# A change to a kernel

A Trainium2 kernel in raw Bass. Each change is traced through the code before it is run; then its result is given, and at the end why.

## The inputs

From the reference program:

~~~python
kernel_name = 'mk_conv_attn_hybrid_d2_conv_nchw128_6d66e5'
~~~

The reference program's inputs, by name, type and shape:

~~~text
x: float32 [8, 128, 56, 56]
L0_conv_offset_w: float32 [18, 128, 3, 3]
L0_conv_offset_b: float32 [18]
L0_conv_conv_w: float32 [128, 128, 3, 3]
L1_attn_Wq: float32 [128, 128]
L1_attn_Wk: float32 [128, 128]
L1_attn_Wv: float32 [128, 128]
L1_ffn_gate_w: float32 [64, 128]
L1_ffn_gate_b: float32 [64]
L1_ffn_weight1: float32 [64, 129, 512]
L1_ffn_weight2: float32 [64, 513, 128]
~~~

## The kernel

This version passes the check below. Parts that the changes do not touch are left out, as marked.

~~~python
from contextlib import ExitStack
import numpy as np
import concourse.bass as bass
from concourse import mybir
F32 = mybir.dt.float32
I32 = mybir.dt.int32
U32 = mybir.dt.uint32
ALU = mybir.AluOpType
ACT = mybir.ActivationFunctionType
AXX = mybir.AxisListType.X
P = 128
B, C, H, W = 8, 128, 56, 56
N = H * W
TILES = -(-N // P)
NP = TILES * P
# ... lines 16 to 18 left out
TAPS = 9
E = 64
TOP = 8
HID = 512
SCALE = float(C) ** -0.5
GROUPS = 32
CHUNK = 512
PER = CHUNK // P
GPI = -(-TILES // PER)
ROWS_OFF = 8
OFF_CHUNKS = H // ROWS_OFF
OFF_W = ROWS_OFF * W
OFF_COLS = 32
TURN = 2 * OFF_W // P
XW = 64
# ... lines 34 to 40 stand in the diff
ROWS_STEP = 6
SLOTS = 32
T1_GROUPS = 4
LAG_S, LAG_V, LAG_T = 6, 7, 8
EXPERTS, WSLOTS = 4, 4
WHALF = EXPERTS * HID
NEG = -3.0e38
EPS = 1e-5
RSQRT_GUESS = float(0x5f3759df)
MIDDLE = 1664
END = ALL + 16
MISC = (
    (0, "E", "vals", -1, 5), (0, "M", "query", -1, 5), (0, "L", "keys", -1, 6),
    (1, "E", "vals", -1, 6), (1, "M", "query", -1, 6),
    (2, "L", "turn_xf", -1, 4),
    (3, "E", "logit", -1, 4), (3, "F", "gstat", 1, 0),
    (4, "L", "keys", 0, 0),
    (5, "E", "vals", 0, 0), (5, "M", "chunk", 1, 0), (5, "L", "query", 0, 0),
    (6, "M", "chunk", 1, 1), (6, "L", "turn_xf", -1, 5),
    (7, "E", "logit", -1, 5), (7, "F", "turn", 1, 0), (7, "M", "chunk", 1, 2), (7, "L", "turn_xf", -1, 6),
    (8, "E", "logit", -1, 6), (8, "M", "chunk", 1, 3), (8, "L", "keys", 0, 1),
    (9, "E", "vals", 0, 1), (9, "F", "turn", 1, 1), (9, "M", "chunk", 1, 4), (9, "L", "query", 0, 1),
    (10, "M", "chunk", 1, 5),
    (11, "F", "turn", 1, 2), (11, "M", "chunk", 1, 6),
    (12, "E", "pm", -1, 0), (12, "F", "turn", 1, 3), (12, "M", "pm", -1, 1), (12, "L", "keys", 0, 2),
    (13, "E", "vals", 0, 2), (13, "F", "pm", -1, 2), (13, "M", "query", 0, 2), (13, "L", "pm", -1, 3),
    (14, "M", "pooled", -1, 0), (14, "L", "turn_xf", 0, 0),
    (15, "E", "logit", 0, 0), (15, "L", "turn_xf", 0, 1),
    (16, "E", "logit", 0, 1), (16, "L", "keys", 0, 3),
    (17, "E", "vals", 0, 3), (17, "M", "query", 0, 3),
    (19, "L", "turn_xf", 0, 2),
    (20, "E", "logit", 0, 2), (20, "L", "keys", 0, 4),
    (21, "E", "vals", 0, 4), (21, "M", "query", 0, 4),
    (23, "L", "turn_xf", 0, 3),
    (24, "E", "logit", 0, 3), (24, "L", "keys", 0, 5),
)
MISC_BY_DVE = ("gstat", "turn", "pooled")
# ... lines 78 to 81 left out
HALF_IMAGE = 4 * OFF_W
FIRST_ORDER = (("rows", 0), ("rows", 1), ("rows", 2), ("chunk", 0), ("rows", 3), ("rows", 4), ("chunk", 1), ("turn", 0),
               ("rows", 5), ("rows", 6), ("setup", 0), ("chunk", 2), ("chunk", 3), ("turn", 1), ("chunk", 4),
               ("chunk", 5), ("turn", 2), ("chunk", 6), ("turn", 3))
LOAD_STEP = 15
def misc_at(step, place):
    b, s = divmod(step, TILES)
    return [(what, b + d, n) for t, at, what, d, n in MISC if t == s and at == place and 0 <= b + d < B]
def misc_order():
    order = [("gstat", 0, 0)]
    for c in range(OFF_CHUNKS):
        order.append(("chunk", 0, c))
        if c % 2 or c == OFF_CHUNKS - 1:
            order.append(("turn", 0, c // 2))
    for step in range(END):
        for place in "EFML":
            order += [u for u in misc_at(step, place) if u[0] not in ("gstat", "chunk", "turn") or u[1] > 0]
    return order
MISC_ORDER = misc_order()
MISC_AT = {u: k for k, u in enumerate(MISC_ORDER)}
assert len(MISC_AT) == len(MISC_ORDER)
def misc_count(use):
    mine = use[0] in MISC_BY_DVE
    return sum((u[0] in MISC_BY_DVE) == mine for u in MISC_ORDER[:MISC_AT[use] + 1])
MISC_COUNT = {u: misc_count(u) for u in MISC_ORDER}
def chunks_of(i):
    total = (i + 1) * P
    return [(k, min(CHUNK, total - k)) for k in range(0, total, CHUNK)]
def chunks_in(t):
    return len(chunks_of(t % TILES)) if 0 <= t < ALL else 0
CHUNKS_BEFORE = [0]
for _t in range(ALL):
    CHUNKS_BEFORE.append(CHUNKS_BEFORE[-1] + chunks_in(_t))
def rows_of(step):
    b, s = divmod(step, TILES)
    n = s - ROWS_STEP
    return [(b + 1, n)] if b + 1 < B and 0 <= n < ROW_GROUPS else []
# ... lines 119 to 140 stand in the diff
    return min(PER, TILES - PER * g)
def image_of(t):
    return divmod(t, TILES)
def t1_slot(t):
    b, i = image_of(t)
    return (GPI * b + i // PER) % T1_GROUPS * PER + i % PER
class Waits:
    def __init__(self, eng):
        self.eng, self.seen = eng, {}
    def __call__(self, sem, n):
# ... lines 151 to 155 left out
        self.after, self.sem, self.n = after, sem, 0
# ... lines 157 to 160 left out
def hybrid_kernel(nc, x_cm, x_tok, off_w, off_b, conv_w, wq, wk, wv, gate_w, gate_b, w1, w2,
                  c_base, c_ident, c_mask, c_group, c_sel, out):
    pair_table = [nc.dram_tensor(f"pair_table{r}", (PLANE, C), F32, kind="Internal").ap() for r in range(2)]
    t2_dram = nc.dram_tensor("t2_dram", (B, P, TILES, C), F32, kind="Internal").ap()
    pm_dram = nc.dram_tensor("pm_dram", (B, E, NP), F32, kind="Internal").ap()
    pooled_dram = nc.dram_tensor("pooled_dram", (B, E, C), F32, kind="Internal").ap()
    rz_dram = nc.dram_tensor("rz_dram", (B, E, 1), F32, kind="Internal").ap()
    o_dram = nc.dram_tensor("o_dram", (B, E, C), F32, kind="Internal").ap()
    with ExitStack() as ctx:
        b1_t = ctx.enter_context(nc.sbuf_tensor("b1_t", [P, E, 4], F32))
        b2 = ctx.enter_context(nc.sbuf_tensor("b2", [P, C], F32))
        ident = ctx.enter_context(nc.sbuf_tensor("ident", [P, P], F32))
        shared = ctx.enter_context(nc.sbuf_tensor("shared", [P, WSLOTS * 2 * WHALF], F32))
        w_in = [[ctx.enter_context(nc.semaphore(f"w{which}_in{r}")) for r in range(WSLOTS)] for which in (1, 2)]
        first_part(nc, x_cm, x_tok, off_w, off_b, conv_w, wq, wk, wv, gate_w, gate_b, w1, w2, b1_t, b2, ident, shared, w_in,
                   c_base, c_ident, c_mask, c_group, c_sel, pair_table, t2_dram, pm_dram, pooled_dram, rz_dram)
        second_part(nc, w1, w2, b1_t, b2, ident, shared, w_in, t2_dram, pm_dram, pooled_dram, rz_dram, o_dram, out)
def expert_slots(shared):
    halves = [shared[:, h * WHALF:(h + 1) * WHALF] for h in range(2 * WSLOTS)]
    return ([h.rearrange("p (e h) -> p e h", e=EXPERTS) for h in halves[0::2]],
            [h.rearrange("p (e j o) -> p e j o", e=EXPERTS, o=C) for h in halves[1::2]])
def load_experts(sp, k, which, w1, w2, shared, w_in):
    r, at = k % WSLOTS, slice(k * EXPERTS, (k + 1) * EXPERTS)
    w1s, w2s = expert_slots(shared)
    if which == 1:
        sp.dma_start(w1s[r], w1[at, 0:C, :].rearrange("e c h -> c e h")).then_inc(w_in[0][r], 16)
# ... lines 187 to 189 left out
def first_part(nc, x_cm, x_tok, off_w, off_b, conv_w, wq, wk, wv, gate_w, gate_b, w1, w2, b1_t, b2, ident, shared, w_in,
               c_base, c_ident, c_mask, c_group, c_sel, pair_table, t2_dram, pm_dram, pooled_dram, rz_dram):
    with ExitStack() as ctx:
        def sb(name, shape, dt=F32):
            return ctx.enter_context(nc.sbuf_tensor(name, shape, dt))
        def psum(name):
            return ctx.enter_context(nc.psum_tensor(name, [P, 512], F32))
        def sem(name):
            return ctx.enter_context(nc.semaphore(name))
        mask = sb("mask", [P, CHUNK + P])
        group = sb("group", [P, P])
# ... lines 201 to 203 left out
        offw_t = sb("offw_t", [P, TAPS, OFF_COLS])
        sel = sb("sel", [P, 18])
        convw_t = sb("convw_t", [P, TAPS, P])
        wv_t = sb("wv_t", [P, P])
        wqk = sb("wqk", [P, P])
        gate_t = sb("gate_t", [P, E])
        xpad = shared[:, 0:HP * XW]
        offs = sb("offs", [P, 2 * OFF_W])
        pos_all = sb("pos", [P, TILES, 18])
        bn_x = offs[:, 0:OFF_CHUNKS * 6].rearrange("p (a k) -> p a k", k=6)
        mv_x = sb("mv_x", [P, 2])
        gstat = sb("gstat", [P, 4])
# ... lines 216 to 220 left out
        g_cols = TAPS * 2 * C
# ... lines 222 to 224 left out
        rows_out = [sb(f"rows_out{r}", [P, ROW_GROUP, C]) for r in range(2)]
        t1 = sb("t1", [P, T1_GROUPS * PER, C])
# ... lines 227 to 230 left out
        vals = sb("vals", [P, SLOTS, P])
        qt = [sb(f"qt{r}", [P, CHUNK]) for r in range(2)]
        prob = sb("prob", [P, 2 * NP])
# ... lines 234 to 237 left out
        prob_t = [sb(f"prob_t{r}", [P, CHUNK]) for r in range(3)]
        t2 = [sb(f"t2_{r}", [P, PER, C]) for r in range(2)]
        xf = sb("xf", [P, SLOTS, C])
        xf_t = sb("xf_t", [P, CHUNK])
        logit = sb("logit", [E, NP])
        lmax = sb("lmax", [E, 1])
        zsum = sb("zsum", [E, 1])
        rz = sb("rz", [E, 1])
        top = sb("top", [E, TOP])
        pooled = sb("pooled", [E, C])
        middle = prob[:, MIDDLE:MIDDLE + N]
        rest = middle[0:E, :]
        pm_tok = middle[:, 0:TILES * E].rearrange("p (t e) -> p t e", e=E)
        qf, qi, tmp, fx1, eq, om, a = (
            middle[:, TILES * (E + a * TAPS):TILES * (E + z * TAPS)].rearrange("p (t k) -> p t k", t=TILES)
            for a, z in ((0, 2), (2, 4), (4, 6), (2, 3), (3, 4), (4, 5), (5, 6)))
        qi = qi.bitcast(I32)
        raw_off = xf[0:18, 0:TAPS, :].rearrange("p s c -> p (s c)")
        raw_conv = xf[:, TAPS:2 * TAPS, :].rearrange("p s c -> p (s c)")
        first_image = keys[:, 0:N]
# ... lines 258 to 264 stand in the diff
        setup_mm, setup_ev = sem("setup_mm"), sem("setup_ev")
        x_in = sem("x_in")
        first_in = [sem(f"first_in{h}") for h in range(2)]
        rows_stored = [sem(f"rows_stored{r}") for r in range(2)]
        gathered = [sem(f"gathered{r}") for r in range(RING)]
        xt_in = [sem(f"xt_in{r}") for r in range(T1_GROUPS)]
        t2_out = [sem(f"t2_out{r}") for r in range(2)]
        pm_out, rz_out, pooled_out = sem("pm_out"), sem("rz_out"), sem("pooled_out")
        stats_done, affine_done, normalised, indexed = (
            sem("stats_done"), sem("affine_done"), sem("normalised"), sem("indexed"))
        indexed_early = sem("indexed_early")
        rows_tp, rows_ev = sem("rows_tp"), sem("rows_ev")
# ... lines 277 to 281 left out
        misc_mm, misc_ev_a, misc_ev_d = sem("misc_mm"), sem("misc_ev_a"), sem("misc_ev_d")
        lmax_done, lexp_done, rz_done, chosen = sem("lmax_done"), sem("lexp_done"), sem("rz_done"), sem("chosen")
        dve_link = sem("dve_link")
        def filled(after, use):
            after(misc_mm, MISC_AT[use] + 1)
        def emptied(after, use):
            after(misc_ev_d if use[0] in MISC_BY_DVE else misc_ev_a, MISC_COUNT[use])
        def prob_at(t, k0, w):
            start = 0 if t % 2 == 0 else 2 * NP - (t % TILES + 1) * P
            return prob[:, start + k0:start + k0 + w]
        def ring_bank(use):
            return bank_r[RING_AT[use] % BANKS]
        def key_chunk(b, k0, w):
            at = slot(b, k0 // P) * P
            return keys[:, at:at + w]
        block = ctx.enter_context(nc.Block())
        @block.sync
        def _(sp):
# ... lines 300 to 303 left out
            def store_rows(k, n):
                at = ROW_GROUPS * k + n
                after(rows_ev, at + 1)
# ... lines 307 to 309 left out
            for dst, src in ((ident[:], c_ident), (raw_off, off_w.rearrange("o c a k -> o (c a k)")),
                             (group[:], c_group)):
                sp.dma_start(dst, src).then_inc(const_in, 16)
            for dst, src in ((sel[:], c_sel), (off_bias[:], off_b.unsqueeze(0).broadcast_to([P, 18])),
                             (base[:], c_base.rearrange("p (t k) -> p t k", k=18)),
                             (raw_conv, conv_w.rearrange("o c a k -> o (c a k)")),
                             (vals[:, 0, :], wq), (vals[:, 1, :], wk), (vals[:, 2, :], wv),
                             (vals[0:E, 3, :], gate_w), (mask[:], c_mask),
# ... lines 318 to 323 left out
            def load_tokens(k):
# ... lines 325 to 330 left out
                at, row = k % T1_GROUPS * PER, b * N + gr * CHUNK
                if group_size(gr) == PER:
                    sp.dma_start(t1[:, at:at + PER, :], x_tok[row:row + CHUNK].rearrange("(t p) c -> p t c", p=P))\
# ... lines 334 to 336 left out
            for n in range(ROW_GROUPS):
# ... lines 338 to 340 left out
            for dst, src in ((b1_t[:], w1[:, C, :].rearrange("e (p j) -> p e j", j=4)),
                             (b2[0:E, :], w2[:, HID, :]), (b2[E:, :], w2[:, HID, :])):
                sp.dma_start(dst, src).then_inc(late_in, 16)
            filled(after, ("chunk", 0, OFF_CHUNKS - 1))
            load_image(1)
            for step in range(END):
# ... lines 347 to 363 left out
                if s == LOAD_STEP and b + 2 < B:
                    filled(after, ("chunk", b + 1, OFF_CHUNKS - 1))
                    after(rows_ev, ROW_GROUPS * (b + 2))
                    load_image(b + 2)
                if 0 <= b - 1 < B:
                    if s == LCHOSEN + 1:
                        after(chosen, b)
                        sp.dma_start(pm_dram[b - 1], logit[:]).then_inc(pm_out, 16)
                        sp.dma_start(rz_dram[b - 1], rz[:]).then_inc(rz_out, 16)
                    if s == POOLED_OUT:
                        emptied(after, ("pooled", b - 1, 0))
                        sp.dma_start(pooled_dram[b - 1], pooled[:]).then_inc(pooled_out, 16)
                if step == (B - 2) * TILES + 16:
                    filled(after, ("chunk", B - 1, OFF_CHUNKS - 1))
                    after(rows_ev, ROW_GROUPS * B)
# ... lines 379 to 391 left out
        def _(pool):
            after = Waits(pool)
            pool.memset(xpad[:], 0.0).then_inc(zeroed, 1)
            pool.memset(prob[:, 0:C], 0.0).then_inc(zeroed, 1)
            pool.memset(offw_t[:], 0.0).then_inc(zeroed, 1)
            pool.memset(offs[:], 0.0).then_inc(zeroed, 1)
            pool.memset(t1[:], 0.0).then_inc(zeroed, 1)
            pool.memset(logit[:], 0.0).then_inc(zeroed, 1)
            after(border_in, 16 * 8)
            for t in range(ALL):
# ... lines 402 to 406 left out
                for r in range(2):
                    after(rows_stored[r], 32 * len(range(r, ROW_GROUPS * (b + 1), 2)))
# ... lines 409 to 415 left out
        def _(act):
            after = Waits(act)
            def normalise(k):
# ... lines 419 to 421 left out
                act.activation(inner, given, ACT.Identity, bias=nb[:, 0:1], scale=rs[:, 0:1]).then_inc(normalised, 1)
            def scale_first(t, p):
# ... lines 424 to 429 left out
                for n in range(3 * p, 3 * p + 3):
                    first = g[t % RING][:, n, 0:C]
                    last = act.activation(first, first, ACT.Copy, scale=wa[:, b % 2, i * TAPS + n:i * TAPS + n + 1])
                last.then_inc(scaled, 1)
            def keep_samples(t, p):
                after(smp_tp, PIECES * t + p + 1)
                act.activation(smp_t[p][:], ring_bank(("smp", t, p))[:, 0:3 * P], ACT.Copy).then_inc(smp_ev, 1)
            def keep_rows(k, n):
                at = ROW_GROUPS * k + n
                after(rows_tp, at + 1)
                after(rows_stored[at % 2], 32 * (at // 2))
                act.activation(rows_out[at % 2][:], ring_bank(("rows", k, n))[:].rearrange("p (i c) -> p i c", c=C),
                               ACT.Copy).then_inc(rows_ev, 1)
            def keep_prob(t, c):
                w = chunks_of(t % TILES)[c][1]
                q = CHUNKS_BEFORE[t] + c
                after(prob_tp, q + 1)
                act.activation(prob_t[q % 3][:, 0:w], ring_bank(("prob", t, c))[:, 0:w], ACT.Copy)\
                   .then_inc(prob_ev, 1)
            def keep_misc(use):
                what, b, n = use
                if what in MISC_BY_DVE:
# ... lines 452 to 484 stand in the diff
                act.dma_start(first_image[:, at:min(at + HALF_IMAGE, N)], x_cm[0][:, at:min(at + HALF_IMAGE, N)])\
                   .then_inc(first_in[h], 16)
            after(zeroed, 6)
            after(setup_mm, 1)
            act.activation(offw_t[:, :, 0:18], bank_r[3][:, 0:TAPS * 18].rearrange("p (t k) -> p t k", k=18),
                           ACT.Copy).then_inc(setup_ev, 1)
            normalise(0)
            for what, n in FIRST_ORDER:
                if what == "rows":
                    keep_rows(0, n)
# ... lines 495 to 506 stand in the diff
                scale_first(0, p)
            for step in range(END):
                b, s = image_of(step)
                v = step - LAG_V
                if 0 <= v < ALL:
                    r = v % 2
                    after(max_done, v + 1)
                    after(t2_done, v - 1)
                    row = prob_at(v, 0, (v % TILES + 1) * P)
                    act.activation(row, row, ACT.Exp, bias=nmax[r][:, 0:1], accum_out=total[r][:, 0:1])\
# ... lines 517 to 520 left out
                for use in misc_at(step, "E"):
# ... lines 522 to 524 left out
                for use in misc_at(step, "F"):
                    keep_misc(use)
                if s == LEXP and 0 <= b - 1 < B:
                    after(lmax_done, b)
                    act.activation(logit[:, 0:N], logit[:, 0:N], ACT.Exp, bias=lmax[:, 0:1],
# ... lines 530 to 538 left out
                for c in inner_rounds(step):
                    if c + 1 < chunks_in(v):
                        keep_prob(v, c + 1)
                    if c == 1:
                        for use in misc_at(step, "M"):
# ... lines 544 to 548 left out
                for use in misc_at(step, "L"):
# ... lines 550 to 553 left out
        def _(dve):
            after = Waits(dve)
            link = Link(after, dve_link)
            def rsqrt(var, n):
                v0, v1, z, s, h = (ln[:, k, 0:n] for k in range(5))
                dve.tensor_scalar(v1, var, EPS, (8.0 / 3.0) ** 2, ALU.add, ALU.mult)
                link(dve.tensor_scalar(v0, var, EPS, (8.0 / 3.0) ** 4, ALU.add, ALU.mult))
                link(dve.tensor_scalar(z.bitcast(I32), v0.bitcast(I32), -0.5, RSQRT_GUESS, ALU.mult, ALU.add))
                for v in (v0, v1):
                    link(dve.tensor_tensor(s, z, z, ALU.mult))
                    link(dve.tensor_tensor(h, s, v, ALU.mult))
                    link(dve.scalar_tensor_tensor(s, h, 10.0 / 3.0, h, ALU.subtract, ALU.mult))
                    link(dve.scalar_tensor_tensor(z, s, 5.0, z, ALU.add, ALU.mult))
                return z
            def image_stats(k, chunks):
                if k:
                    after(x_in, 16 * k)
                for c in chunks:
# ... lines 572 to 574 left out
                    last = dve.bn_stats(bn_x[:, c, :], xpad[:, at:at + ROWS_OFF * XW] if k else
                                        first_image[:, c * OFF_W:(c + 1) * OFF_W])
                if c == OFF_CHUNKS - 1:
                    link(last)
                    link(dve.bn_aggr(mv_x[:], bn_x[:].rearrange("p a k -> p (a k)")))
                    squares = dve.scalar_tensor_tensor(mv_x[:, 1:2], mv_x[:, 0:1], mv_x[:, 0:1], mv_x[:, 1:2],
                                                       ALU.mult, ALU.add)
                    if k == 0:
                        link(squares)
                        squares = dve.tensor_scalar(mv_x[:], mv_x[:], W / XW, None, ALU.mult)
                    squares.then_inc(stats_done, 1)
            def affine(k):
                mean, sq, var = gstat[:, 0:1], gstat[:, 1:2], gstat[:, 2:3]
                emptied(after, ("gstat", k, 0))
                link(dve.scalar_tensor_tensor(gstat[:, 3:4], mean, mean, sq, ALU.mult, ALU.subtract))
                link(dve.tensor_scalar(var, gstat[:, 3:4], -1.0, None, ALU.mult))
                y = rsqrt(var, 1)
                dve.tensor_copy(rs[:], y)
                dve.scalar_tensor_tensor(nb[:], mean, -1.0, y, ALU.mult, ALU.mult)\
# ... lines 594 to 599 left out
            def index_cells(k, tiles):
                pos, q, cell = views(tiles)[0:3]
                emptied(after, ("turn", k, 0 if tiles == EARLY_TILES else 3))
# ... lines 603 to 613 left out
            def index_weights(k, tiles):
                fy, fx = views(tiles)[4:6]
                o, e, f, d = om[:, tiles, :], eq[:, tiles, :], fx1[:, tiles, :], a[:, tiles, :]
                dve.tensor_scalar(o, fy, -1.0, 1.0, ALU.mult, ALU.add)
                link(dve.tensor_tensor(d, fy, e, ALU.mult))
                link(dve.tensor_tensor(f, o, fx, ALU.mult))
                link(dve.tensor_tensor(table_of(wb, k, tiles), d, f, ALU.add))
                link(dve.tensor_tensor(o, o, e, ALU.mult))
            def index_first(k, tiles):
                fy, fx = views(tiles)[4:6]
                o, e, f, d = om[:, tiles, :], eq[:, tiles, :], fx1[:, tiles, :], a[:, tiles, :]
                link(dve.tensor_scalar(d, fx, -1.0, 1.0, ALU.mult, ALU.add))
                link(dve.tensor_tensor(d, d, fy, ALU.mult))
                link(dve.tensor_scalar(f, e, -1.0, 1.0, ALU.mult, ALU.add))
                link(dve.tensor_tensor(d, d, f, ALU.mult))
                link(dve.tensor_tensor(table_of(wa, k, tiles), d, o, ALU.add))
            def index_rows(k, tiles):
                qy, qx = views(tiles)[6:8]
                e, d = eq[:, tiles, :], a[:, tiles, :]
                link(dve.scalar_tensor_tensor(d, qx, 2.0, e, ALU.mult, ALU.subtract))
                link(dve.tensor_scalar(d, d, 1.0, None, ALU.add))
                dve.scalar_tensor_tensor(table_of(idx, k, tiles), qy, float(BLOCK), d, ALU.mult, ALU.add)\
# ... lines 636 to 642 left out
            def add_second(t, p):
# ... lines 644 to 647 left out
                for n in range(3 * p, 3 * p + 3):
                    first = g[t % RING][:, n, 0:C]
                    last = dve.scalar_tensor_tensor(first, g[t % RING][:, n, C:],
                                                    wb[:, b % 2, i * TAPS + n:i * TAPS + n + 1], first,
                                                    ALU.mult, ALU.add)
                last.then_inc(sampled, 1)
            def keep_scores(t, c):
                k0, w = chunks_of(t % TILES)[c]
                q = CHUNKS_BEFORE[t] + c
                after(scored, q + 1)
                m = mask[:, CHUNK + P - w:] if c == chunks_in(t) - 1 else mask[:, 0:w]
                dve.tensor_tensor_reduce(prob_at(t, k0, w), ring_bank(("score", t, c))[:, 0:w], m, 1.0, NEG, ALU.add, ALU.max,
                                         cmax[t % 2][:, c:c + 1]).then_inc(score_ev, 1)
            def keep_misc(use):
                what, b, n = use
                if what not in MISC_BY_DVE:
# ... lines 664 to 679 stand in the diff
            keep_misc(("gstat", 0, 0))
            affine(0)
            after(weights_in, 16 * 10)
            keep_misc(("turn", 0, 0))
            index(0, EARLY_TILES)
            for j in range(1, 4):
                keep_misc(("turn", 0, j))
            index(0, slice(TURN, TILES))
            for p in range(PIECES):
                add_second(0, p)
            for step in range(END):
                b, s = image_of(step)
                ts, v, t = step - LAG_S, step - LAG_V, step - LAG_T
                if 0 <= t < ALL:
# ... lines 694 to 699 left out
                    dve.scalar_tensor_tensor(t2[k % 2][:, j, :], attn_ps, inv_total[:, 0:1], t1[:, t1_slot(t), :],
                                             ALU.mult, ALU.add).then_inc(t2_done, 1)
# ... lines 702 to 707 left out
                if 0 <= n < ALL and (n % TILES % PER == PER - 1 or n % TILES == TILES - 1):
                    nb_, i = image_of(n)
                    m = i % PER + 1
                    at, first = t1_slot(n - m + 1), slot(nb_, i - m + 1)
# ... lines 712 to 714 left out
                    for j in range(m):
                        dve.tensor_scalar(vals[:, first + j, :], t1[:, at + j, :], mv_a[:, at + j, 0:1], y[:, j:j + 1],
                                          ALU.subtract, ALU.mult).then_inc(xn_done, 1)
                if 0 <= t < ALL and (t % TILES % PER == PER - 1 or t % TILES == TILES - 1):
                    tb, i = image_of(t)
                    m, k = i % PER + 1, GPI * tb + i // PER
                    at, first = k % 2 * PER, slot(tb, i - m + 1)
                    after(stats_b, t + 1)
                    if tb >= 1 and i >= PER:
                        filled(after, ("pooled", tb - 1, 0))
                    elif tb >= 2:
                        filled(after, ("pooled", tb - 2, 0))
                    y = rsqrt(mv_b[:, at:at + m, 1], m)
                    for j in range(m):
                        dve.tensor_scalar(xf[:, first + j, :], t2[k % 2][:, j, :], mv_b[:, at + j, 0:1], y[:, j:j + 1],
                                          ALU.subtract, ALU.mult).then_inc(xf_done, 1)
                for use in misc_at(step, "E") + misc_at(step, "F"):
                    keep_misc(use)
                if step < ALL:
# ... lines 734 to 736 left out
                    dve.tensor_tensor(row, ring_bank(("conv", step, 0))[:, 0:P], row, ALU.add).then_inc(t1_done, 1)
# ... lines 738 to 753 left out
                for use in misc_at(step, "M") + misc_at(step, "L"):
                    keep_misc(use)
                if b + 1 < B:
                    if s == STATS_A:
                        image_stats(b + 1, range(0, 4))
                    if s == STATS_B:
                        image_stats(b + 1, range(4, OFF_CHUNKS))
# ... lines 761 to 772 left out
                if 0 <= b - 1 < B:
                    if s == LMAX:
                        emptied(after, ("logit", b - 1, GPI - 1))
                        dve.tensor_reduce(lmax[:, 0:1], logit[:, 0:N], AXX, ALU.max, negate=True).then_inc(lmax_done, 1)
                    if s == LTOP:
                        after(lexp_done, b)
                        after(rz_out, 16 * (b - 1))
                        dve.reciprocal(rz[:], zsum[:]).then_inc(rz_done, 1)
                        link(dve.max(top[:], logit[:, 0:N]))
                    if s == LREPLACE:
                        link(dve.match_replace(rest, top[:], logit[:, 0:N], 0.0))
                    if s == LCHOSEN:
                        dve.tensor_tensor(logit[:, 0:N], logit[:, 0:N], rest, ALU.subtract).then_inc(chosen, 1)
# ... lines 786 to 795 stand in the diff
                    what, t, n = RING_ORDER[k - BANKS]
                    if what == "smp":
                        after(smp_ev, PIECES * t + n + 1)
                    elif what == "rows":
                        after(rows_ev, ROW_GROUPS * t + n + 1)
                    elif what == "score":
# ... lines 802 to 807 stand in the diff
                after(normalised, k + 1)
                free_ring(("rows", k, n))
                for i in range(ROW_GROUP):
                    at = (1 + 2 * (ROW_GROUP * n + i)) * XW
                    last = pe.transpose(ring_bank(("rows", k, n))[:, i * P:(i + 1) * P], xpad[:, at:at + 2 * XW], ident[:])
# ... lines 813 to 864 stand in the diff
            for n in range(TAPS):
                last = pe.transpose(bank_r[3][:, n * 18:(n + 1) * 18],
                                    raw_off.rearrange("o (c t) -> o c t", t=TAPS)[:, :, n], ident[0:18, 0:18])
            last.then_inc(setup_mm, 1)
            fill_misc(("gstat", 0, 0))
            after(zeroed, 6)
            after(setup_ev, 1)
            for what, k in FIRST_ORDER:
                if what == "rows":
# ... lines 874 to 886 stand in the diff
                    fill_misc((what, 0, k))
            after(setup_ev, 7)
            for step in range(END):
                ts, v = step - LAG_S, step - LAG_V
                b, i = image_of(step)
                def turn_samples(p):
                    use = ("smp", step, p)
                    bank = ring_bank(use)
                    after(sampled, PIECES * step + p + 1)
                    free_ring(use)
                    for n in range(3):
                        last = pe.transpose(bank[:, n * P:(n + 1) * P], g[step % RING][:, 3 * p + n, 0:C], ident[:])
                    last.then_inc(smp_tp, 1)
                def products(p):
                    after(smp_ev, PIECES * step + p + 1)
                    if p == 0:
                        free_ring(("conv", step, 0))
                    for n in range(3 * p, 3 * p + 3):
                        last = pe.matmul(ring_bank(("conv", step, 0))[:, 0:P], smp_t[p][:, n % 3 * P:(n % 3 + 1) * P], convw_t[:, n, :],
# ... lines 906 to 908 left out
                def scores(c):
                    tb, ti = image_of(ts)
                    k0, w = chunks_of(ti)[c]
                    emptied(after, ("query", tb, ti // PER))
                    free_ring(("score", ts, c))
                    k, at = GPI * tb + ti // PER, ti % PER * P
                    pe.matmul(ring_bank(("score", ts, c))[:, 0:w], qt[k % 2][:, at:at + P], key_chunk(tb, k0, w),
                              start=True, stop=True).then_inc(scored, 1)
                def turn_prob(c):
                    use = ("prob", v, c)
                    k0, w = chunks_of(v % TILES)[c]
                    after(exp_done, v + 1)
                    free_ring(use)
                    for n in range(w // P):
                        last = pe.transpose(ring_bank(use)[:, n * P:(n + 1) * P], prob_at(v, k0 + n * P, P), ident[:])
                    last.then_inc(prob_tp, 1)
                def attend(c):
# ... lines 926 to 929 left out
                    if c == 0:
                        emptied(after, ("vals", tb, ti // PER))
                        after(t2_done, v)
                    for n in range(w // P):
                        at = k0 // P + n
                        last = pe.matmul(attn_ps, prob_t[q % 3][:, n * P:(n + 1) * P], vals[:, slot(tb, at), :],
# ... lines 936 to 943 left out
                for use in misc_at(step, "E"):
# ... lines 945 to 950 left out
                for use in misc_at(step, "F"):
# ... lines 952 to 959 left out
                for c in rounds:
# ... lines 961 to 966 left out
                    if c == 1:
                        for use in misc_at(step, "M"):
# ... lines 969 to 971 left out
                for use in misc_at(step, "L"):
                    fill_misc(use)
def second_part(nc, w1, w2, b1_t, b2, ident, shared, w_in, t2_dram, pm_dram, pooled_dram, rz_dram, o_dram, out):
# ... lines 975 to 979 left out
    PAIRS = B // 2
    CH = [(k, min(CHUNK, N - k)) for k in range(0, N, CHUNK)]
    UNITS = len(CH)
    HALF = UNITS // 2
    HALVES = ((0, HALF * CHUNK), (HALF * CHUNK, N))
# ... lines 985 to 988 left out
    with ExitStack() as ctx:
        def sb(name, shape):
            return ctx.enter_context(nc.sbuf_tensor(name, shape, F32))
        def psum(name):
            return ctx.enter_context(nc.psum_tensor(name, [P, 512], F32))
        def sem(name):
            return ctx.enter_context(nc.semaphore(name))
        res = sb("res", [P, B, N])
        w1s, w2s = expert_slots(shared)
        stage = [sb(f"stage{r}", [P, NP - HALF * CHUNK]) for r in range(STAGES)]
        pl = sb("pl", [P, 4, C])
        pooled_t = sb("pooled_t", [P, E, COLS])
        rz = sb("rz_all", [P, PAIRS])
# ... lines 1002 to 1004 left out
        ysb = [sb(f"ysb{r}", [P, C]) for r in range(2)]
        o_all = w1s[0].rearrange("p g h -> p (g h)")[:, 0:PAIRS * C].rearrange("p (a c) -> p a c", c=C)
        out_w = w1s[1].rearrange("p g h -> p (g h)")[:, 0:PAIRS * C].rearrange("p (a c) -> p a c", c=C)
        bank_h = [psum(f"bank_h{r}") for r in range(2)]
        bank_x = [psum(f"bank_x{r}") for r in range(2)]
        bank_y = [psum(f"bank_y{r}") for r in range(2)]
        bank_q = [psum(f"bank_q{r}") for r in range(2)]
        bank_r = bank_q + bank_h + bank_x + bank_y
# ... lines 1013 to 1029 left out
        def _(pool):
# ... lines 1031 to 1033 left out
            for k in range(TURN_PIECES):
# ... lines 1035 to 1038 left out
                pool.dma_start(stage[k % STAGES][:, 0:(n1 - n0) * C].rearrange("p (t c) -> p t c", c=C),
# ... lines 1040 to 1053 left out
        def _(sp):
            sp.dma_start(pl[:], pooled_dram.rearrange("b e c -> (b e) c").rearrange("(a p) c -> p a c", p=P))\
              .then_inc(small_in, 16)
            for h in range(2):
                sp.dma_start(rz[E * h:E * (h + 1), :], rz_dram.rearrange("(p h) e a -> h e (p a)", h=2)[h],
# ... lines 1059 to 1067 left out
        def _(act):
            act.wait_ge(padded, 3)
            act.wait_ge(pooled_tp, 1)
            act.activation(pooled_t[:, :, 0:B].rearrange("p e b -> p b e"),
                           bank_q[0][:].rearrange("p (b e) -> p b e", b=B), ACT.Copy).then_inc(pooled_ev, 1)
# ... lines 1073 to 1082 left out
            def keep_turned(units):
                for n in units:
                    if n % 2:
# ... lines 1086 to 1088 left out
                        act.activation(res[:, b, k0:k0 + w], bank_q[1][:, 0:w], ACT.Copy).then_inc(res_a, 1)
            for k in range(ROUNDS + 3):
                if k < ROUNDS:
# ... lines 1092 to 1094 left out
                    act.activation(hsb[k % 2][:], bank_h[k % 2][:], ACT.Copy).then_inc(first_ev, 1)
# ... lines 1096 to 1113 left out
        def _(dve):
# ... lines 1115 to 1121 left out
            for k in range(ROUNDS + 2):
# ... lines 1123 to 1136 left out
                if y >= 0:
# ... lines 1138 to 1140 left out
                    dve.tensor_copy(ysb[y % 2][:], bank_y[y % 2][:, 0:C]).then_inc(y_ev, 1)
            dve.wait_ge(small_in, 48)
            dve.wait_ge(o_in, 32)
            dve.tensor_tensor(o_all, o_all, b2[:].unsqueeze(1).broadcast_to([P, PAIRS, C]), ALU.add)\
               .then_inc(o_biased, 1)
            dve.wait_ge(o_biased, 1)
            dve.tensor_tensor(out_w, o_all, rz[:].unsqueeze(2).broadcast_to([P, PAIRS, C]), ALU.mult)\
# ... lines 1148 to 1150 left out
            for n in range(B * UNITS):
# ... lines 1152 to 1156 left out
                dve.tensor_tensor(piece, bank_r[n % 8][:, 0:w], piece, ALU.add).then_inc(added, 1)
        @block.tensor
        def _(pe):
            pe.wait_ge(small_in, 48)
            for a in range(4):
                last = pe.transpose(bank_q[0][:, a * P:(a + 1) * P], pl[:, a, :], ident[:])
            last.then_inc(pooled_tp, 1)
            pe.wait_ge(pooled_ev, 1)
            def first(k):
# ... lines 1166 to 1172 left out
            def turn(k):
# ... lines 1174 to 1176 left out
                for j in range(J):
                    last = pe.transpose(bank_x[k % 2][:, j * P:(j + 1) * P],
                                        hsb[k % 2][:].rearrange("p (q j) -> p j q", j=J)[:, j, :], ident[:])
                last.then_inc(turned, 1)
            def second(k):
# ... lines 1182 to 1185 left out
                for j in range(J):
                    for g in range(G):
                        last = pe.matmul(bank_y[k % 2][COLS * g:COLS * (g + 1), 0:C], act_h[k % 2][:, j, g, :],
                                         w2s[k % WSLOTS][:, g, j, :], start=(j == 0), stop=(j == J - 1))
                last.then_inc(second_mm, 1)
            def turn_tokens(units):
                for n in units:
# ... lines 1193 to 1198 left out
                    for at in range(0, w, P):
                        m = min(P, w - at)
                        c0 = k0 + at - (HALF * CHUNK if j >= HALF else 0)
                        last = pe.transpose(bank_q[n % 2][:, at:at + m], stage[piece % STAGES][0:m, c0:c0 + C],
                                            ident[0:m, 0:m])
                    last.then_inc(res_tp, 1)
            for k in range(ROUNDS + 2):
                if k < ROUNDS:
                    first(k)
# ... lines 1208 to 1216 left out
            for n in range(B * UNITS):
# ... lines 1218 to 1221 left out
                c0 = k0 - (HALF * CHUNK if j >= HALF else 0)
# ... lines 1223 to 1225 left out
                pe.matmul(bank_r[n % 8][:, 0:w], out_w[E * h:E * (h + 1), p, :],
# ... lines 1227 to 1230 left out
def shape_constants():
# ... lines 1232 to 1237 left out
    mask = np.zeros((P, CHUNK + P), np.float32)
    mask[:, CHUNK:] = np.where(np.arange(P)[None, :] > np.arange(P)[:, None], NEG, 0.0)
    of = np.arange(P) // (C // GROUPS)
    sel = (np.arange(P)[:, None] % OFF_COLS == np.arange(18)[None, :]).astype(np.float32)
    return [base.reshape(P, TILES * 18).astype(np.float32), np.eye(P, dtype=np.float32), mask,
            ((of[:, None] == of[None, :]) * (GROUPS / C * XW / W)).astype(np.float32), sel]
def kernel(**inputs):
# ... lines 1245 to 1248 left out
    given = [x.reshape(B, C, N), np.ascontiguousarray(x.transpose(0, 2, 3, 1)).reshape(B * N, C)]
# ... lines 1250 to 1254 left out
    args.append(nc.dram_tensor("out_dram", (B, C, N), F32, kind="ExternalOutput").ap())
    hybrid_kernel(nc, *args)
    r = run_bass_kernel_spmd(nc, [arrays], core_ids=[0])
    return r.results[0]["out_dram"].reshape(B, C, H, W)
~~~

## The check

Each version is built for the chip and then run in the instruction-level simulator with its race detector on. The run must end, and the outputs must be finite and agree with the reference within bounds. A version can fail by a data race, a semaphore race, a deadlock, NaN or inf, wrong values, a read of memory that it has not written, or a refusal by the build. The simulator fills memory that was never written with NaN and refuses most reads of bytes that still belong to an earlier tile.

## Change 1, to the kernel above

~~~diff
--- before.py
+++ after.py
@@ -34,7 +34,7 @@
 BLOCK = 2 * XW
 PLANE = HP * BLOCK
 RING = 5
-BANKS = 6
+BANKS = 7
 PIECES = 3
 ROW_GROUP = 4
 ROW_GROUPS = H // (2 * ROW_GROUP)
@@ -119,22 +119,29 @@
 def inner_rounds(step):
     return range(1, max(chunks_in(step - LAG_V), chunks_in(step - LAG_S) - 2, 2))
 def ring_order():
-    order = [("rows", 0, n) for n in range(ROW_GROUPS)]
+    order = [("gstat", 0, 0)]
+    for what, n in FIRST_ORDER:
+        order += [("setup", 0, r) for r in range(3)] if what == "setup" else [(what, 0, n)]
     for step in range(END):
         ts, v = step - LAG_S, step - LAG_V
         if step < ALL:
             order += [("smp", step, p) for p in range(PIECES)]
         order += [("score", ts, c) for c in range(min(chunks_in(ts), 3))]
+        order += misc_at(step, "E")
         order += [("rows", *k) for k in rows_of(step)]
         if step < ALL:
             order.append(("conv", step, 0))
+        order += misc_at(step, "F")
         order += [("prob", v, c) for c in range(min(chunks_in(v), 2))]
         for c in inner_rounds(step):
             order += [("prob", v, c + 1)] if c + 1 < chunks_in(v) else []
             order += [("score", ts, c + 2)] if c + 2 < chunks_in(ts) else []
+            order += misc_at(step, "M") if c == 1 else []
+        order += misc_at(step, "L")
     return order
 RING_ORDER = ring_order()
 RING_AT = {u: k for k, u in enumerate(RING_ORDER)}
+assert len(RING_AT) == len(RING_ORDER)
 def slot(b, i):
     return ((GPI * b + i // PER) * PER + i % PER) % SLOTS
 def group_size(g):
@@ -258,7 +265,7 @@
         zero = prob[0:XW, 0:C]
         cells = [t.rearrange("(q j) c -> q j c", j=2) for t in pair_table]
         bank_r = [psum(f"bank_r{r}") for r in range(BANKS)]
-        bank_o, bank_misc = psum("bank_o"), psum("bank_misc")
+        bank_o = psum("bank_o")
         attn_ps = bank_o[:, 0:P]
         const_in, weights_in, late_in = sem("const_in"), sem("weights_in"), sem("late_in")
         zeroed, border_in = sem("zeroed"), sem("border_in")
@@ -452,33 +459,33 @@
                     return
                 filled(after, use)
                 if what == "chunk":
-                    last = act.activation(offs[:, n % 2 * OFF_W:(n % 2 + 1) * OFF_W], bank_misc[:, 0:OFF_W], ACT.Copy)
+                    last = act.activation(offs[:, n % 2 * OFF_W:(n % 2 + 1) * OFF_W], ring_bank(use)[:, 0:OFF_W], ACT.Copy)
                 elif what == "keys":
                     w = group_size(n) * P
                     after(scored, CHUNKS_BEFORE[max(b if n else b - 1, 0) * TILES])
-                    last = act.activation(key_chunk(b, n * CHUNK, w), bank_misc[:, 0:w], ACT.Copy)
+                    last = act.activation(key_chunk(b, n * CHUNK, w), ring_bank(use)[:, 0:w], ACT.Copy)
                 elif what == "vals":
                     at, m = slot(b, n * PER), group_size(n)
                     last = act.activation(vals[:, at:at + m, :],
-                                          bank_misc[:, 0:m * P].rearrange("p (t c) -> p t c", c=P), ACT.Copy)
+                                          ring_bank(use)[:, 0:m * P].rearrange("p (t c) -> p t c", c=P), ACT.Copy)
                 elif what == "query":
                     w, k = group_size(n) * P, GPI * b + n
                     if k >= 2:
                         pb, pg = divmod(k - 2, GPI)
                         after(scored, CHUNKS_BEFORE[pb * TILES + pg * PER + group_size(pg)])
-                    last = act.activation(qt[k % 2][:, 0:w], bank_misc[:, 0:w], ACT.Copy)
+                    last = act.activation(qt[k % 2][:, 0:w], ring_bank(use)[:, 0:w], ACT.Copy)
                 elif what == "turn_xf":
                     w = group_size(n) * P
-                    last = act.activation(xf_t[:, 0:w], bank_misc[:, 0:w], ACT.Copy)
+                    last = act.activation(xf_t[:, 0:w], ring_bank(use)[:, 0:w], ACT.Copy)
                 elif what == "logit":
                     w = min(CHUNK, N - n * CHUNK)
                     after(pm_out, 16 * b)
-                    last = act.activation(logit[:, n * CHUNK:n * CHUNK + w], bank_misc[0:E, 0:w], ACT.Identity,
+                    last = act.activation(logit[:, n * CHUNK:n * CHUNK + w], ring_bank(use)[0:E, 0:w], ACT.Identity,
                                           bias=gate_bias[:, 0:1])
                 elif what == "pm":
                     m = min(8, TILES - 8 * n)
                     last = act.activation(pm_tok[:, 8 * n:8 * n + m, :],
-                                          bank_misc[:, 0:m * E].rearrange("p (t e) -> p t e", e=E), ACT.Copy)
+                                          ring_bank(use)[:, 0:m * E].rearrange("p (t e) -> p t e", e=E), ACT.Copy)
                 last.then_inc(misc_ev_a, 1)
             for h in range(2):
                 at = h * HALF_IMAGE
@@ -495,12 +502,12 @@
                 elif what == "setup":
                     after(setup_mm, 2)
                     for r in range(2):
-                        act.activation(convw_t[:, 4 * r:4 * r + 4, :], bank_r[r][:].rearrange("p (t o) -> p t o", o=P),
+                        act.activation(convw_t[:, 4 * r:4 * r + 4, :], ring_bank(("setup", 0, r))[:].rearrange("p (t o) -> p t o", o=P),
                                        ACT.Copy).then_inc(setup_ev, 1)
-                    act.activation(convw_t[:, 8, :], bank_r[2][:, 0:P], ACT.Copy).then_inc(setup_ev, 1)
-                    act.activation(wv_t[:], bank_r[2][:, P:2 * P], ACT.Copy).then_inc(setup_ev, 1)
-                    act.activation(wqk[:], bank_r[2][:, 2 * P:3 * P], ACT.Copy, scale=SCALE).then_inc(setup_ev, 1)
-                    act.activation(gate_t[:], bank_r[2][:, 3 * P:3 * P + E], ACT.Copy).then_inc(setup_ev, 1)
+                    act.activation(convw_t[:, 8, :], ring_bank(("setup", 0, 2))[:, 0:P], ACT.Copy).then_inc(setup_ev, 1)
+                    act.activation(wv_t[:], ring_bank(("setup", 0, 2))[:, P:2 * P], ACT.Copy).then_inc(setup_ev, 1)
+                    act.activation(wqk[:], ring_bank(("setup", 0, 2))[:, 2 * P:3 * P], ACT.Copy, scale=SCALE).then_inc(setup_ev, 1)
+                    act.activation(gate_t[:], ring_bank(("setup", 0, 2))[:, 3 * P:3 * P + E], ACT.Copy).then_inc(setup_ev, 1)
                 else:
                     keep_misc((what, 0, n))
             for p in range(PIECES):
@@ -664,16 +671,16 @@
                     return
                 filled(after, use)
                 if what == "gstat":
-                    last = dve.tensor_copy(gstat[:, 0:2], bank_misc[:, 0:2])
+                    last = dve.tensor_copy(gstat[:, 0:2], ring_bank(use)[:, 0:2])
                 elif what == "turn":
                     m = min(TURN, TILES - TURN * n)
                     last = dve.tensor_tensor(pos_all[:, TURN * n:TURN * n + m, :],
-                                             bank_misc[:, 0:m * 18].rearrange("p (t k) -> p t k", k=18),
+                                             ring_bank(use)[:, 0:m * 18].rearrange("p (t k) -> p t k", k=18),
                                              off_bias[:].unsqueeze(1).broadcast_to([P, m, 18]), ALU.add)
                 elif what == "pooled":
                     after(pooled_out, 16 * b)
                     after(rz_done, b + 1)
-                    last = dve.tensor_scalar(pooled[:], bank_misc[0:E, 0:C], rz[:, 0:1], None, ALU.mult)
+                    last = dve.tensor_scalar(pooled[:], ring_bank(use)[0:E, 0:C], rz[:, 0:1], None, ALU.mult)
                 last.then_inc(misc_ev_d, 1)
             after(zeroed, 4)
             image_stats(0, range(OFF_CHUNKS))
@@ -786,10 +793,6 @@
         @block.tensor
         def _(pe):
             after = Waits(pe)
-            def free_misc(use):
-                k = MISC_AT[use]
-                if k >= 1:
-                    emptied(after, MISC_ORDER[k - 1])
             def free_ring(use):
                 k = RING_AT[use]
                 if k >= BANKS:
@@ -802,6 +805,10 @@
                         after(score_ev, CHUNKS_BEFORE[t] + n + 1)
                     elif what == "conv":
                         after(t1_done, t + 1)
+                    elif what == "setup":
+                        after(setup_ev, (2, 3, 7)[n])
+                    elif what != "prob":
+                        emptied(after, (what, t, n))
                     else:
                         after(prob_ev, CHUNKS_BEFORE[t] + n + 1)
             def turn_rows(k, n):
@@ -813,52 +820,55 @@
                 last.then_inc(rows_tp, 1)
             def fill_misc(use):
                 what, b, n = use
-                free_misc(use)
+                free_ring(use)
+                bank = ring_bank(use)
                 if what == "gstat":
                     after(stats_done, b + 1)
-                    last = pe.matmul(bank_misc[:, 0:2], group[:], mv_x[:], start=True, stop=True)
+                    last = pe.matmul(bank[:, 0:2], group[:], mv_x[:], start=True, stop=True)
                 elif what == "chunk":
                     after(normalised, b + 1)
                     rows = xpad[:].rearrange("p (y x) -> p y x", x=XW)
                     for k in range(TAPS):
                         y, x, q = n * ROWS_OFF + k // 3, k % 3, k % 4
-                        last = pe.matmul(bank_misc[q * OFF_COLS:(q + 1) * OFF_COLS, 0:OFF_W]
+                        last = pe.matmul(bank[q * OFF_COLS:(q + 1) * OFF_COLS, 0:OFF_W]
                                          .rearrange("o (y x) -> o y x", x=W), offw_t[:, k, :],
                                          rows[:, y:y + ROWS_OFF, x:x + W], start=(k < 4), stop=(k + 4 >= TAPS))
                 elif what == "turn":
+                    emptied(after, ("chunk", b, min(2 * n + 1, OFF_CHUNKS - 1)))
                     for k in range(min(TURN, TILES - TURN * n)):
-                        last = pe.matmul(bank_misc[:, k * 18:(k + 1) * 18], offs[:, k * P:(k + 1) * P], sel[:],
+                        last = pe.matmul(bank[:, k * 18:(k + 1) * 18], offs[:, k * P:(k + 1) * P], sel[:],
                                          start=True, stop=True)
                 elif what == "keys":
                     at, m = slot(b, n * PER), group_size(n)
                     after(xn_done, b * TILES + n * PER + m)
                     for k in range(m):
-                        last = pe.transpose(bank_misc[:, k * P:(k + 1) * P], vals[:, at + k, :], ident[:])
+                        last = pe.transpose(bank[:, k * P:(k + 1) * P], vals[:, at + k, :], ident[:])
                 elif what == "vals":
                     emptied(after, ("keys", b, n))
                     for k in range(group_size(n)):
-                        last = pe.matmul(bank_misc[:, k * P:(k + 1) * P], key_chunk(b, n * CHUNK + k * P, P), wv_t[:],
+                        last = pe.matmul(bank[:, k * P:(k + 1) * P], key_chunk(b, n * CHUNK + k * P, P), wv_t[:],
                                          start=True, stop=True)
                 elif what == "query":
                     w = group_size(n) * P
-                    last = pe.matmul(bank_misc[:, 0:w], wqk[:], key_chunk(b, n * CHUNK, w), start=True, stop=True)
+                    last = pe.matmul(bank[:, 0:w], wqk[:], key_chunk(b, n * CHUNK, w), start=True, stop=True)
                 elif what == "turn_xf":
                     at, m = slot(b, n * PER), group_size(n)
                     after(xf_done, b * TILES + n * PER + m)
                     for k in range(m):
-                        last = pe.transpose(bank_misc[:, k * P:(k + 1) * P], xf[:, at + k, :], ident[:])
+                        last = pe.transpose(bank[:, k * P:(k + 1) * P], xf[:, at + k, :], ident[:])
                 elif what == "logit":
                     w = group_size(n) * P
                     emptied(after, ("turn_xf", b, n))
-                    last = pe.matmul(bank_misc[0:E, 0:w], gate_t[:], xf_t[:, 0:w], start=True, stop=True)
+                    last = pe.matmul(bank[0:E, 0:w], gate_t[:], xf_t[:, 0:w], start=True, stop=True)
                 elif what == "pm":
                     after(chosen, b + 1)
                     for k in range(min(8, TILES - 8 * n)):
                         at = (8 * n + k) * P
-                        last = pe.transpose(bank_misc[:, k * E:(k + 1) * E], logit[:, at:at + P], ident[0:E, 0:E])
+                        last = pe.transpose(bank[:, k * E:(k + 1) * E], logit[:, at:at + P], ident[0:E, 0:E])
                 elif what == "pooled":
+                    emptied(after, ("pm", b, 3))
                     for k in range(TILES):
-                        last = pe.matmul(bank_misc[0:E, 0:C], pm_tok[:, k, :], xf[:, slot(b, k), :],
+                        last = pe.matmul(bank[0:E, 0:C], pm_tok[:, k, :], xf[:, slot(b, k), :],
                                          start=(k == 0), stop=(k == TILES - 1))
                 last.then_inc(misc_mm, 1)
             after(const_in, 16 * 3)
@@ -874,13 +884,15 @@
                     turn_rows(0, k)
                 elif what == "setup":
                     after(weights_in, 16 * 10)
-                    after(rows_ev, ROW_GROUPS)
+                    first = [ring_bank(("setup", 0, r)) for r in range(3)]
+                    for r in range(3):
+                        free_ring(("setup", 0, r))
                     for n in range(TAPS):
-                        pe.transpose(bank_r[n // 4][:, n % 4 * P:(n % 4 + 1) * P],
+                        pe.transpose(first[n // 4][:, n % 4 * P:(n % 4 + 1) * P],
                                      raw_conv.rearrange("o (c t) -> o c t", t=TAPS)[:, :, n], ident[:])
-                    pe.transpose(bank_r[2][:, P:2 * P], vals[:, 2, :], ident[:])
-                    pe.matmul(bank_r[2][:, 2 * P:3 * P], vals[:, 0, :], vals[:, 1, :], start=True, stop=True)
-                    pe.transpose(bank_r[2][:, 3 * P:3 * P + E], vals[0:E, 3, :], ident[0:E, 0:E]).then_inc(setup_mm, 1)
+                    pe.transpose(first[2][:, P:2 * P], vals[:, 2, :], ident[:])
+                    pe.matmul(first[2][:, 2 * P:3 * P], vals[:, 0, :], vals[:, 1, :], start=True, stop=True)
+                    pe.transpose(first[2][:, 3 * P:3 * P + E], vals[0:E, 3, :], ident[0:E, 0:E]).then_inc(setup_mm, 1)
                 else:
                     if what == "turn":
                         after(weights_in, 16 * 10)
~~~

### Trace

1. The hunks in order.
- `BANKS = 6` to 7.
- `ring_order()` now starts with gstat, then FIRST_ORDER with "setup" expanded to three entries. It adds the E, F, M and L misc uses to each step, and an assert on uniqueness.
- `bank_misc` goes; `bank_o` stays.
- ACT `keep_misc` reads `ring_bank(use)`.
- ACT setup copies read `ring_bank(("setup", 0, r))`.
- DVE `keep_misc` reads `ring_bank(use)`.
- `free_misc` goes.
- `free_ring` gains a setup branch and a misc branch.
- `fill_misc` uses the ring, with new waits for "turn" (chunk emptied) and "pooled" (pm 3 emptied).
- PE setup replaces `after(rows_ev, ROW_GROUPS)` by three `free_ring` calls.

2. Space and names. PSUM tensors are 7 + 1 = 8 of [P, 512] fp32, 2 KiB each, the same eight banks as 6 + 2. `misc_at`, `FIRST_ORDER`, `rows_of` and `MISC` are all defined before `RING_ORDER = ring_order()`. Uniqueness: rows of image 0 come only from FIRST_ORDER and later ones from `rows_of` with b + 1. The d = 1 misc uses start at image 1, and gstat 0 is added once. The assert holds.

3. Prologue indices. gstat is 0, rows0-2 are 1-3, chunk0 4, rows3 5, rows4 6, chunk1 7, turn0 8, rows5 9, rows6 10, setup 11-13 (banks 4, 5, 6), chunk2 14, chunk3 15, turn1 16, chunk4 17, chunk5 18, turn2 19, chunk6 20, turn3 21. The off_w transposes still use fixed `bank_r[3]`. Does rows2 (index 3, bank 3) overwrite them? PE runs `after(setup_ev, 1)` before the FIRST_ORDER loop, and ACT increments `setup_ev` on its copy out of `bank_r[3]`. gstat goes earlier, but to bank 0. Closed.

4. Setup banks. Index 11 waits on index 4 (chunk0 emptied), 12 on rows3 (`rows_ev` 4), 13 on rows4 (`rows_ev` 5). The removed `rows_ev` 7 wait guarded fixed banks 0-2, which setup no longer touches; its operands `raw_conv` and `vals` come from DMAs under `weights_in`. Next users: chunk5 (18) waits `setup_ev` 2, turn2 (19) 3, chunk6 (20) 7. ACT increments are 1 for offw_t, 2 and 3 for the two four-tap copies, then 4, 5, 6, 7 for the copies from the third bank. `(2, 3, 7)[n]` matches.

5. Branch order in `free_ring`. "setup" is tested, then `what != "prob"` catches gstat, chunk, turn, keys and the rest, with the key `(what, t, n)` that `MISC_COUNT` holds; prob falls to the last branch. Correct.

6. The removed `free_misc` also ordered data. First `offs`: turn0 reads both halves, so it needs chunk0 and chunk1. The new wait is `emptied(chunk, min(2n+1, 6))`: 1, 3, 5, 6. ACT is strict FIFO per the Trainium skill's page on PSUM, so chunk1 emptied covers chunk0. Reverse direction: ACT writes chunk2 into half 0 only after `filled(chunk2)`. `misc_mm` counts in PE order, turn0 lies before chunk2, and the Trainium skill's TensorE page says matmuls complete in program order. Closed in the steady state too: turn0 at 7F, chunk2 at 7M; turn1 9F, chunk4 9M; turn2 11F, chunk6 11M.

7. `bn_x` aliases `offs[:, 0:42]`. Could DVE start statistics of the next image while turn3 reads? DVE itself waited for turn3 filled at 12F before draining it. In the prologue chunk0 needs `normalised`, which comes after `stats_done` and affine. Closed, unless STATS_A lies between the chunks of one image; its value is left out and unchanged, and gstat at 3F must follow STATS_B, so those steps lie in another part of the cycle.

8. Other chains.
- `vals` waits `emptied(keys)`. `query` has no such wait, but every query follows its vals on PE (0E then 0M, 5E then 5L, 9E then 9L, 13E then 13M).
- `xf_t`: logit waits turn_xf emptied. The next turn_xf is written after its own fill, after the logit matmul on PE (2L/3E/6L/7E/7L/8E, 14L/15E/15L/16E).
- `pm_tok`: pooled needs all four pm copies; `emptied(("pm", b, 3))` is the last in ACT order (12E, 12M, 13F, 13L, then 14M).
- `logit` rewritten at 15E: `filled` implies the pm transposes are done.
- DVE's xf overwrite still waits `filled(pooled)`, which follows turn_xf and pm on PE.
- `qt` rewrites keep their `scored` wait.

9. Deadlock question: DVE drains E and F misc before conv, while PE has scores, E, rows and conv before F. If the entry 7 back from F were the conv of the same step, PE and DVE would wait on each other.
- s=3: behind gstat are conv, logit, three scores, smp2, smp1. The seventh is smp1.
- s=7: ts tile 1 has 1 score: conv, rows, logit, score, smp2-0. Seventh is smp0.
- s=9: the same shape with vals. Seventh is smp0.
- s=11: conv, rows, 2 scores, smp2-0. Seventh is smp0.
- s=12: conv, rows, pm, 2 scores, smp2, smp1. Seventh is smp1.
Never that conv, so no cycle. With six banks, 7-9 would still miss the scores; no count is on the edge.

10. Conv has at most rows, E, 3 scores, smp2, smp1 behind it: the seventh is an ACT sample. E has 3 scores and 3 samples, so its seventh is in the previous step. Prob 0 may wait for score 0, which DVE reaches before F and conv.

11. Pooled is drained by DVE after all scores, though PE fills it in round c=1. At s=14 ts tile 8 has 3 chunks and v tile 7 has 2, so `inner_rounds` is range(1, 2) and no score follows pooled. Its seventh is smp2 (prob, prob, conv, 3 scores, smp2). The L turn_xf waits on score0, drained before M. No cycle. M is always emitted, since `inner_rounds` contains 1 even in the tail.

12. Does PE's real order match the ring's? Printed lines show E, F, rounds with M at c == 1, and L in the same sequence. The rows, products and first probs sit in lines left out. ACT's copy positions for samples and rows are likewise left out. The ring was already consistent with those before; the misc placement uses the gaps printed around them.

13. End of prologue to loop: smp(0, 0..2) are 22, 23, 24, waiting chunk3, turn1, chunk4; conv 25 waits chunk5. All drained before or without the loop. Zero regions: each misc fill begins with start=True in its own quadrants, chunk with `k < 4` on the four column tiles, and the ring bank is free by then, so no open group is cleared.

14. Semaphores: `misc_mm` is raised only by PE, `misc_ev_a` only by ACT and `misc_ev_d` only by DVE, each in MISC_ORDER sequence, so several uses in flight do not make a threshold ambiguous.

15. Weighing: the riskiest new access is the turn matmul's read of `offs` now that the chain is gone, closed by the new chunk wait and by PE order. Second is the DVE F drain against the ring depth, closed by the counts of step 9. What remains is the unseen interleave on PE and ACT. The forecast is a pass.

Verdict before the run: it passes the check (chance of passing: 87 in 100).

### Result

The version passed the check. It also gave the right result on a Trainium2 chip.

## Why change 1 passed

A near version failed with a data race:

~~~text
RaceCondition: Single-core race (core 0)
READ(offs) without proper synchronization with prior op WRITE(offs) which is Activation instruction #8, but this READ is only synchronized with Activation instructions through #5.
Prior Instruction I-6159 : ACT Activation wait:S[misc_mm]>=2 out=[dt.float32@offs_set:[[896, 128], [1, 448]]] in=[dt.float32@bank_r4_set:[[512, 128], [1, 448]], 0, 1, 0] func=ActivationFunctionType.Copy  update:S[misc_ev_a]++1
[cut]
~~~

From that version to this one:

~~~diff
--- before.py
+++ after.py
@@ -835,4 +835,5 @@
                                          rows[:, y:y + ROWS_OFF, x:x + W], start=(k < 4), stop=(k + 4 >= TAPS))
                 elif what == "turn":
+                    emptied(after, ("chunk", b, min(2 * n + 1, OFF_CHUNKS - 1)))
                     for k in range(min(TURN, TILES - TURN * n)):
                         last = pe.matmul(bank[:, k * 18:(k + 1) * 18], offs[:, k * P:(k + 1) * P], sel[:],
@@ -866,4 +867,5 @@
                         last = pe.transpose(bank[:, k * E:(k + 1) * E], logit[:, at:at + P], ident[0:E, 0:E])
                 elif what == "pooled":
+                    emptied(after, ("pm", b, 3))
                     for k in range(TILES):
                         last = pe.matmul(bank[0:E, 0:C], pm_tok[:, k, :], xf[:, slot(b, k), :],
~~~

The weak place is the loss of the single-bank chain. The old `free_misc` made PE wait until the previous misc use had been emptied. For `("turn", 0, 0)` that meant chunk 1 had been copied into `offs`.

In the ring, `("turn", 0, 0)` has index 8, so `free_ring` waits only for index 1, `("rows", 0, 0)`. Chunk 0 is index 4 and chunk 1 is index 7, and neither copy is covered. The line `emptied(after, ("chunk", b, min(2 * n + 1, OFF_CHUNKS - 1)))` restores the order: PE waits for chunk 1, and the copy of chunk 0 precedes it on ACT.

The near version lacks that line. Its message names an ACT copy from `bank_r4` that waits for `misc_mm>=2` and writes 448 columns of `offs`. That is chunk 0: 4 % 7 = 4, and it is the second misc fill. The unsynchronized read of `offs` is likely the turn matmul. "Only synchronized with Activation instructions through #5" fits a wait on rows 0.

The rule comes from the code and the message: a wait that frees a PSUM bank covers the copy that last emptied that bank, and the earlier copies of that engine; it does not order SBUF data that a later copy, out of another bank, produced.

The trace in hindsight. The forecast was right. Step 6 decided it: it found that the removed chain ordered `offs` and named the new wait.

Step 10 is false where it says of conv that "its seventh is an ACT sample". At s=19 there is no E use and no rows, so three scores and three samples stand behind conv. The seventh back is score 3 of step 18. DVE drains it a step earlier, so no cycle follows. Its "Prob 0 may wait for score 0" is also off for the scores of the same step: at s=3, with gstat, conv, logit and three scores behind prob 0, the seventh back is smp2, and it is prob 1 that reaches score 0. DVE reaches score 0 before F and conv, so no cycle follows there either.

Step 12 rests on left-out lines, and "A local permutation would not put two uses of one bank less than seven entries apart" is a guess. The pass settles that order for this version in the simulator, and the chip run gave the right result.

The indices of steps 3, 4 and 13 and the counts of steps 9 and 11 recount correctly.

To carry over. When a single shared PSUM bank is replaced by a ring, list the SBUF data that the old emptied-before-refill wait also ordered, and check each consumer in the prologue, where the ring's own wait may reach back only to an unrelated use.
